# A change to a kernel

A Trainium2 kernel in raw Bass. Each change is traced through the code before it is run; then its result is given, and at the end why.

## The inputs

From the reference program:

~~~python
kernel_name = 'mk_conv_preact_d2_conv_nchw256_r2_a3f990'
~~~

The reference program's inputs, by name, type and shape:

~~~text
x: float32 [4, 128, 96, 96]
L0_conv_qkv_w: float32 [256, 128]
L0_conv_qkv_conv_w: float32 [256, 1, 3, 3]
L0_conv_conv5_w: float32 [128, 1, 3, 3]
L0_conv_conv7_w: float32 [128, 1, 3, 3]
L0_conv_conv9_w: float32 [128, 1, 3, 3]
L0_conv_proj_w: float32 [128, 128]
L0_conv_temperature: float32 [1, 8, 1, 1]
L1_conv_w1: float32 [128, 128, 3, 3]
L1_conv_gamma1: float32 [128]
L1_conv_beta1: float32 [128]
L1_conv_w2: float32 [128, 128, 3, 3]
L1_conv_gamma2: float32 [128]
L1_conv_beta2: float32 [128]
~~~

## The kernel

This version passes the check below. Parts that the changes do not touch are left out, as marked.

~~~python
from contextlib import ExitStack
import numpy as np
import concourse.bass as bass
from concourse import mybir
F32 = mybir.dt.float32
F16 = mybir.dt.float16
BF16 = mybir.dt.bfloat16
ALU = mybir.AluOpType
ACT = mybir.ActivationFunctionType
AX = mybir.AxisListType
ds = bass.ds
NIMG, C, H, W = 4, 128, 96, 96
HW = H * W
HEADS = 8
HD = C // HEADS
GC = 4
NG = C // GC
GPH = HD // GC
SB = 50
S2B = 2 * SB
WP = W + 2
ROWS = 4
CH = ROWS * W
NCH = H // ROWS
KT, KPB = 14, 3
NKB = -(-S2B // KT)
KROWS = 3 * 3 * KT
KCOLS = NKB * KT
MT, MPB, RUN = 7, 3, 4
NMB = -(-W // MT)
MROWS = 3 * 6 * MT
MCOLS = NMB * MT
EDGES = (((0, 0), (SB // RUN, SB % RUN)), (((SB - 2) // RUN, (SB - 2) % RUN), ((S2B - 2) // RUN, (S2B - 2) % RUN)))
PADN = WP * WP
# ... lines 35 to 37 left out
def constants():
# ... lines 39 to 46 left out
    ana = np.zeros((H, S2B), np.float32)
    syn = np.zeros((S2B, H), np.float32)
    for band, (a, s) in enumerate(((dec_lo[::-1], rec_lo[::-1]), (dec_hi[::-1], rec_hi[::-1]))):
        for n in range(SB):
            for t in range(taps):
                if 0 <= 2 * n + t - 4 < H:
                    ana[2 * n + t - 4, band * SB + n] = a[t]
                if 0 <= 2 * n - t + 1 < H:
                    syn[band * SB + n, 2 * n - t + 1] = s[t]
# ... lines 56 to 58 left out
    rows_moved = np.zeros((3, H, KCOLS), np.float32)
    for di in range(3):
        for h in range(H):
            if 0 <= h - di + 1 < H:
                rows_moved[di, h, :S2B] = ana[h - di + 1]
    high = rows_moved.astype(np.float16)
    low = (rows_moved - high.astype(np.float32)).astype(np.float16)
    key_place = np.stack([high, low, high]).transpose(0, 1, 3, 2).reshape(3, 3, NKB, KT, H)
    key_place = key_place.transpose(0, 1, 3, 2, 4).reshape(KROWS, NKB * H)
    key_part = np.repeat(np.array([[1, 0], [1, 0], [0, 1]], np.float32), 3 * KT, axis=0)
    both = np.zeros((2, 3, W, NMB * MT), np.float32)
    for band in range(2):
        for dj in range(3):
            moved = np.zeros((H, SB), np.float32)
            for m in range(SB):
                if 0 <= m + dj - 1 < SB:
                    moved[:, m] = ana[:, band * SB + m + dj - 1]
            both[band, dj, :, :W] = moved.astype(np.float64) @ syn[band * SB:(band + 1) * SB].astype(np.float64)
    high = both.astype(np.float16)
    low = (both - high.astype(np.float32)).astype(np.float16)
    map_place = np.stack([high, low, high]).transpose(0, 1, 2, 4, 3).reshape(3, 6, NMB, MT, W)
    map_place = map_place.transpose(0, 1, 3, 2, 4).reshape(MROWS, NMB * W)
    map_part = np.repeat(np.array([[1, 0], [1, 0], [0, 1]], np.float32), 6 * MT, axis=0)
    project = ana.astype(np.float64).T @ ana.astype(np.float64)
    null_cols = np.zeros((2, 2, 2, 2), np.float32)
    for side, first in enumerate((0, SB - 2)):
        rows = [first, first + 1, SB + first, SB + first + 1]
        null_cols[side] = np.linalg.eigh(project[np.ix_(rows, rows)])[1][:, :2].T.reshape(2, 2, 2)
    group_mean = np.kron(np.eye(NG), np.full((GC, GC), 1.0 / GC)).astype(np.float32)
    first_of_group = np.zeros((C, NG), np.float32)
    first_of_group[np.arange(NG) * GC, np.arange(NG)] = 1
    pick = np.tile(np.concatenate([np.eye(2 * HD), 2 * np.eye(2 * HD)], 1), (RUN, 1)).astype(np.float32)
    return {
        "ana": parts(ana), "key_place": key_place, "key_part": key_part, "map_place": map_place, "map_part": map_part,
        "key_diag": np.tile(np.eye(KT, dtype=np.float16), (9, 1)),
        "map_diag": np.tile(np.eye(MT, dtype=np.float16), (18, 1)), "null_cols": null_cols.reshape(-1),
        "group_mean": group_mean, "first_of_group": first_of_group, "pick": pick,
        "eye16": np.eye(HD, dtype=np.float32), "eye": np.eye(C, dtype=np.float32),
    }
# ... lines 98 to 103 stand in the diff
            return ctx.enter_context(nc.sbuf_tensor(name, shape, dt))
        def sem(name):
            return ctx.enter_context(nc.semaphore(name))
        QCH = 4
        NPC = NCH // QCH
        NBUF = 3
# ... lines 110 to 116 stand in the diff
        wk_t = sb("b1_wk_t", [C, C])
        wk = sb("b1_wk", [C, C])
        wv_t = sb("b1_wv_t", [C, C])
        w_image = sb("b1_w_image", [C, 2, 2, C])
        bias = sb("b1_bias", [C, NIMG, 2])
        key_taps = sb("b1_key_taps", [C, 9])
# ... lines 123 to 130 left out
        bn = sb("b1_bn", [C, STATS, 6])
# ... lines 132 to 134 left out
        psum_k = [ctx.enter_context(nc.psum_tensor(f"b1_pk{i}", [C, 512], F32)) for i in range(NBK)]
        psum_s = ctx.enter_context(nc.psum_tensor("b1_ps", [C, 512], F32))
        psum_t = ctx.enter_context(nc.psum_tensor("b1_pt", [C, 512], F32))
        s_w = sem("b1_weights_in")
        s_raw = sem("b1_raw_taps_in")
        s_x = [[sem(f"b1_x{b}_third_in{k}") for k in range(3)] for b in range(NIMG)]
# ... lines 141 to 156 left out
        s_hi = sem("b1_chunk_copied")
        s_lo = sem("b1_key_chunk_split")
        s_st = [[sem(f"b1_{n}_stored{k}") for k in range(NBUF)] for n in ("keys", "values")]
        s_zs = sem("b1_zero_rows_stored")
        s_zero = sem("b1_zero_row_ready")
        s_pad = sem("b1_pads_zeroed")
# ... lines 163 to 168 stand in the diff
            piece, v, pos = piece_of(k)
            return b * NCH + piece * QCH + pos
# ... lines 171 to 177 stand in the diff
                sp.dma_start(dst[:], src).then_inc(s_w, 16)
            sp.dma_start(query_taps[:], d["query_taps_flat"].rearrange("(c t) -> c t", c=C)).then_inc(s_w, 16)
            for k in (1, 2):
                load_third(0, k)
            for dst, src in ((first, d["first_of_group"]), (p["kraw"], d["key_taps_by_row"]), (p["qraw"], d["query_taps_by_row"]),
                             (p["qpart"], d["map_part"]), (p["kpart"], d["key_part"])):
                sp.dma_start(dst[:], src).then_inc(s_raw, 16)
            for n in range(NIMG * NPC):
                b, piece = n // NPC, n % NPC
# ... lines 187 to 192 stand in the diff
                sp.wait_ge(s_one, NIMG * NPC // NBUF * 16)
            sp.wait_ge(s_us, 16)
        @block.gpsimd
        def _(pool):
            nc.gpsimd.memset(khl[:], 0.0).then_inc(s_pad, 1)
# ... lines 198 to 204 stand in the diff
                count[0] += 1
                ins.then_inc(s_pool, 1)
                pool.wait_ge(s_pool, count[0])
            G = nc.gpsimd
            pool.wait_ge(s_raw, 5 * 16)
            pool.wait_ge(s_scale, 1)
            for raw, scale, n, reps, high, part, out in (
                    (p["kraw"], p["kscale"], KROWS, 3, p["khi"], p["kpart"], p["kparts"]),
                    (p["qraw"], p["qscale"], MROWS, 6, p["qhi"], p["qpart"], p["mparts"])):
                raw_v = raw[:].rearrange("p (c t) -> p c t", c=C)
                wait(G.tensor_tensor(raw_v, raw_v, scale[:].unsqueeze(2).broadcast_to([n, C, reps]), ALU.mult))
                wait(G.tensor_copy(high[:], raw[:]))
                wait(G.tensor_tensor(raw[:], raw[:], high[:], ALU.subtract))
                wait(G.tensor_scalar(high[:], high[:], part[:, 0:1], None, ALU.mult))
                wait(G.tensor_scalar(raw[:], raw[:], part[:, 1:2], None, ALU.mult))
                wait(G.tensor_tensor(out[:], raw[:], high[:], ALU.add))
        @block.vector
        def _(dve):
            count = [0]
            V = nc.vector
            def wait(ins):
                count[0] += 1
                ins.then_inc(s_prep, 1)
# ... lines 228 to 237 left out
            wait(V.reciprocal(wk_inv, wk_max))
            V.tensor_tensor(key_unscale[:], wk_max, key_tap_max, ALU.mult).then_inc(s_ready, 1)
            for k, v in enumerate((key_tap_max, query_tap_max, wk_inv)):
                wait(V.tensor_scalar(placed[:, k, :], eye[:], v, None, ALU.mult))
            dve.sem_inc(s_rows, 1)
            def stats(b, first, last):
# ... lines 244 to 250 stand in the diff
                wait(V.bn_aggr(mv[:], bn[:].rearrange("p a b -> p (a b)")))
                dve.sem_inc(s_mean, 1)
            def deviation(b):
                dve.wait_ge(s_var, b * 2 + 1)
                wait(V.tensor_copy(col[:, 0:1], psum_s[:, 0:1]))
                wait(V.tensor_tensor(col[:, 1:2], mv[:, 0:1], col[:, 0:1], ALU.subtract))
# ... lines 257 to 262 left out
            def image_weights(b):
# ... lines 264 to 270 left out
                for v, w in enumerate((wk_t, wv_t)):
                    wait(V.tensor_scalar(w_image[:, b % 2, v, :], w[:], p["rstd"][:, b:b + 1], None, ALU.mult))
# ... lines 273 to 278 left out
            for k, (n, scale) in enumerate(((KROWS, p["kscale"]), (MROWS, p["qscale"]))):
# ... lines 280 to 287 left out
            for b in range(NIMG):
                for k in range(2 * NCH):
# ... lines 290 to 293 left out
                    g = b * 2 * NCH + k
                    dve.wait_ge(s_hi, g + 1)
                    slot = (b * NPC + piece) % NBUF
                    high, low = (khl[:, slot, pos * ROWS:(pos + 1) * ROWS, q, 1:1 + W] for q in range(2))
                    V.scalar_tensor_tensor(low, psum_k[g % NBK][:, 0:CH].rearrange("p (r c) -> p r c", c=W),
                                           bias[:, b, 0:1], high, ALU.add, ALU.subtract).then_inc(s_lo, 1)
                    if b + 1 < NIMG:
# ... lines 301 to 308 left out
                        if n == NCH - 1:
# ... lines 310 to 319 left out
        def _(act):
            act.wait_ge(s_zero, 1)
            for b in range(NIMG):
                for row in (0, WP - 1):
                    act.dma_start(d["vpad"][:, b * PADN + row * WP:b * PADN + (row + 1) * WP], zero[:]).then_inc(s_zs, 16)
# ... lines 325 to 329 left out
            for b in range(NIMG):
                act.wait_ge(s_bias, b + 1)
                for k in range(2 * NCH):
                    piece, v, pos = piece_of(k)
                    g, n = b * 2 * NCH + k, b * NPC + piece
                    if k == ROOT and b + 1 < NIMG:
                        root(b + 1)
                    if pos == 0 and n >= NBUF:
                        act.wait_ge(s_st[v][n % NBUF], n // NBUF * 16)
                    act.wait_ge(s_mm, g + 1)
                    src = psum_k[g % NBK][:, 0:CH].rearrange("p (r c) -> p r c", c=W)
                    rows = slice(pos * ROWS, (pos + 1) * ROWS)
                    dst = vout[:, n % NBUF, rows, 1:1 + W] if v else khl[:, n % NBUF, rows, 0, 1:1 + W]
                    nc.scalar.activation(dst, src, ACT.Identity, bias=bias[:, b, v:v + 1]).then_inc(s_hi, 1)
                    if v and pos == QCH - 1:
                        act.wait_ge(s_hi, g + 1)
                        at = b * PADN + (WP + piece * QCH * ROWS * WP)
                        act.dma_start(d["vpad"][:, at:at + QCH * ROWS * WP],
                                      vout[:, n % NBUF, :, :].rearrange("p r c -> p (r c)")).then_inc(s_st[1][n % NBUF], 16)
            for s_one in s_st[1]:
                act.wait_ge(s_one, NIMG * NPC // NBUF * 16)
            act.wait_ge(s_zs, NIMG * 2 * 16)
        @block.tensor
        def _(pe):
            def group_sum(b, which):
                pe.wait_ge(s_mean, b * 2 + which + 1)
                src = mv[:, 0:1] if which == 0 else col[:, 2:3]
                nc.tensor.matmul(psum_s[:, 0:1], gmean[:], src, start=True, stop=True).then_inc(s_var, 1)
            def image_bias(b):
                pe.wait_ge(s_wb, b + 1)
                for v, w in enumerate((wk_t, wv_t)):
                    ins = nc.tensor.matmul(psum_s[:, v:v + 1], w[:], p["nmr"][:, b:b + 1], start=True, stop=True)
                ins.then_inc(s_bsum, 1)
# ... lines 363 to 368 left out
            for b in range(NIMG):
                for k in range(2 * NCH):
                    piece, v, pos = piece_of(k)
                    g = b * 2 * NCH + k
# ... lines 373 to 379 left out
                        nc.tensor.matmul(psum_t[:, 0:2 * NIMG * NG], ones[:], spread[:].rearrange("p a b g -> p (a b g)"),
                                         start=True, stop=True).then_inc(s_rsum, 1)
                    if g >= NBK:
                        old_b, old_k = (g - NBK) // (2 * NCH), (g - NBK) % (2 * NCH)
                        if piece_of(old_k)[1]:
                            pe.wait_ge(s_hi, g - NBK + 1)
# ... lines 386 to 392 stand in the diff
        def sb(name, shape, dt=F32):
            return ctx.enter_context(nc.sbuf_tensor(name, shape, dt))
        def sem(name):
# ... lines 396 to 434 stand in the diff
        s_xl = sem("b2_x_lo")
        s_rm = sem("b2_map_taps_spread")
        s_rk = sem("b2_key_taps_spread")
        s_pe = sem("b2_job_summed")
        s_hi = sem("b2_job_hi_copied")
        s_dve = sem("b2_job_split")
# ... lines 441 to 450 left out
        NTK = -(-NKB // KPB)
        NTM = -(-NMB // MPB)
# ... lines 453 to 466 left out
        for c, kinds in enumerate(SLOTS):
            for kind in kinds.split():
                if kind == "tk":
                    jobs.append((kind, next(tk_jobs), 0))
                elif kind == "mq":
                    jobs.append((kind, next(mq_jobs), 0))
                else:
                    jobs.append((kind, (c - LAG[kind]) % GC, int(c < LAG[kind])))
            row_end.append(len(jobs) - 1)
        J = len(jobs)
        assert J == 3 * GC + NTM + NTK
        at = {(kind, c): n for n, (kind, c, old) in enumerate(jobs)}
        assert at["u", GC - 1] < at["mq", 0]
# ... lines 480 to 497 left out
        def vhalf(slot, half):
            return vacc[:, slot % 2, half * HALF * W:(half + 1) * HALF * W]
        LOOPS = (NG - 2 * GPH) // PAIR
        assert PEEL + LOOPS * PAIR + GPH == NG
        TAIL = LEAD + (NG - 1) * J + count(J - 1, LAST)
# ... lines 503 to 526 stand in the diff
                slot = k % 2
# ... lines 528 to 537 stand in the diff
                if ahead:
                    load_slab((i + 2) * (SLAB * WP) + image * (2 * WP), slot)
            def store_gram(head):
                sp.wait_ge(s_gout, head * GPARTS + (GPARTS + 1))
                sp.sem_inc(s_carry, 1)
                for r in range(RUN):
                    rows = slice(r * 2 * HD, (r + 1) * 2 * HD)
                    sp.dma_start(d["gram"][rows, ds(head * (NIMG * 4 * HD), NIMG * 4 * HD)].rearrange("f (b e) -> f b e", b=NIMG),
                                 gout[r::RUN, :, r, :]).then_inc(s_gst, 16)
                sp.dma_start(d["gcor"][:, ds(head * (NIMG * HD), NIMG * HD)], gcor[:]).then_inc(s_gst, 16)
# ... lines 548 to 559 left out
            for slot in range(2):
                sp.wait_ge(s_xin[slot], NG // 2 * LOAD)
                sp.wait_ge(s_kin[slot], NG // 2 * LOAD)
# ... lines 563 to 566 left out
        def _(pool):
            for t in ya:
                nc.gpsimd.memset(t[:], 0.0).then_inc(s_z, 1)
            pool.wait_ge(s_z, 2)
            def low_x(i, slot, part):
                pool.wait_ge(s_xh, i * 2 + (part + 1))
                for im in range(2 * part, 2 * part + 2):
                    nc.gpsimd.tensor_tensor(xh[1][:, slot, im, :, :].rearrange("h c w -> h (c w)"),
                                            xraw[:, slot, im * GC * W:(im + 1) * GC * W],
                                            xh[0][:, slot, im, :, :].rearrange("h c w -> h (c w)"),
                                            ALU.subtract).then_inc(s_xl, 1)
            def spread_taps(i, slot):
                for r, diag, parts, n, signal in ((rm, map_diag, p["mparts"], NM, s_rm),
                                                  (rk, key_diag, p["kparts"], GC * 3, s_rk)):
                    rows, _, _, cols = r.shape
                    nc.gpsimd.tensor_tensor(r[:, slot, :, :], parts[:, ds(i * n, n)].unsqueeze(2).broadcast_to([rows, n, cols]),
                                            diag[:].unsqueeze(1).broadcast_to([rows, n, cols]), ALU.mult).then_inc(signal, 1)
# ... lines 584 to 589 left out
            def null_products(head, side):
# ... lines 591 to 593 left out
                for j in range(2):
                    nc.gpsimd.tensor_tensor(
                        eprod[:, side * 2 + j, :, :].rearrange("p s (n r) -> p s n r", r=2),
# ... lines 597 to 599 left out
            def null_adds(head):
                pool.wait_ge(s_estep, head * ESTEPS + 8)
                pool.sem_inc(s_carry, 1)
                for side in range(2):
                    nc.gpsimd.tensor_tensor(esum[:, side * 2:side * 2 + 2, :], esum[:, side * 2:side * 2 + 2, :],
                                            eprod[:, side * 2:side * 2 + 2, 1, :], ALU.add).then_inc(s_estep, 1)
# ... lines 606 to 610 left out
            def edges(head, parity, i, j, part):
                if j == 0:
                    if part == 0:
                        wait_done(pool, i, at["u", GC - 1], MID)
# ... lines 615 to 630 left out
            def body(k, i, how, head=None):
                if how != LAST and not (isinstance(i, int) and i + 2 >= NG):
                    pool.wait_ge(s_pe, i * J + LEAD)
# ... lines 634 to 643 left out
            pool.wait_ge(s_c, 7 * 16)
# ... lines 645 to 666 left out
        def target(n, part, k):
            kind, c, old = jobs[n]
# ... lines 669 to 677 left out
        def built(kind, j, part, slot, b):
            wide, per, total, dst, n = {"mq": (MT, MPB, NMB, tm, NM), "tk": (KT, KPB, NKB, tk, GC * 3)}[kind]
            nb = min(per, total - j * per)
            return (dst[part][:, slot, :, j * per * wide:(j * per + nb) * wide].rearrange("p m (b o) -> p b m o", o=wide),
                    b[0:W, 0:nb * n * wide].rearrange("p (b m o) -> p b m o", b=nb, m=n))
# ... lines 683 to 687 left out
        lead = [("tk", j) for j in range(NTK)] + [("mq", j) for j in range(NTM)]
        @block.scalar
        def _(act):
            act.wait_ge(s_z, 2)
            act.wait_ge(s_c, 7 * 16)
            def normalise(i, slot, loads, im):
                if im == 0:
                    act.wait_ge(s_xin[slot], loads * LOAD)
                piece = xraw[:, slot, im * GC * W:(im + 1) * GC * W]
                nc.scalar.activation(piece, piece, ACT.Identity,
                                     bias=p["row_stats"][0:H, ds(i + (NIMG * NG + im * NG), 1)],
                                     scale=p["row_stats"][0:H, ds(i + im * NG, 1)]).then_inc(s_xn, 1)
            def high_x(i, slot, part):
                act.wait_ge(s_xn, i * NIMG + (2 * part + 2))
                nc.scalar.copy(xh[0][:, slot, 2 * part:2 * part + 2, :, :].rearrange("h b c w -> h (b c w)"),
                               xraw[:, slot, 2 * part * GC * W:(2 * part + 2) * GC * W]).then_inc(s_xh, 1)
            def product(out, slot, half, t):
                src = vin[:, slot, :].rearrange("p (r c) -> p r c", c=WP)[:, half * HALF:(half + 1) * HALF, t:t + W]
                return nc.scalar.activation(out.rearrange("p (r c) -> p r c", c=W), src, ACT.Copy, scale=vtaps[:, t:t + 1])
# ... lines 707 to 717 left out
            def copy_gram(head, e):
# ... lines 719 to 721 left out
                if e < GPARTS - 1:
                    ins = nc.scalar.copy(gout[:, 2 * e:2 * e + 2, :, :].rearrange("p b r f -> p b f r"),
                                         gbank[:].rearrange("p (b f r) -> p b f r", b=2, r=RUN))
                else:
                    ins = nc.scalar.copy(gcor[:], gbank[0:HD, 0:NIMG * HD])
                ins.then_inc(s_gout, 1)
            def body(k, i, pairs, how, gram=None):
                for n, (kind, c, old) in enumerate(jobs):
# ... lines 730 to 742 left out
                    act.wait_ge(s_pe, i * J + (count(n, how) + LEAD))
                    nc.scalar.copy(*target(n, 0, k)).then_inc(s_hi, 1)
                    if gram is not None and n - 1 in [-1] + row_end and chunk(k, n) in COPY_AT:
                        copy_gram(gram, COPY_AT.index(chunk(k, n)))
            act.sem_inc(s_gout, 1)
            for im in range(NIMG):
# ... lines 749 to 760 stand in the diff
                body(i, i, 0, MID)
            with act.Fori(0, LOOPS) as hh:
                for k in range(PAIR):
                    body(PEEL + k, hh * PAIR + (PEEL + k), hh * (PAIR // 2), MID, hh * 2 + k // GPH)
            for i in range(NG - GPH, NG):
                body(i, i, 0, LAST if i + 1 == NG else MID, HEADS - 2)
            act.wait_ge(s_pe, TAIL + 1)
            nc.scalar.copy(*target(at["u", GC - 1], 0, NG)).then_inc(s_hi, 1)
# ... lines 769 to 771 left out
        def _(dve):
# ... lines 773 to 776 left out
            dve.wait_ge(s_c, 7 * 16)
            def tap(k, i, m, last):
                slot, half, t = k % 2, m // TAPS, m % TAPS + 3
                src = vin[:, slot, :].rearrange("p (r c) -> p r c", c=WP)[:, half * HALF + t // 3:(half + 1) * HALF + t // 3,
                                                                          t % 3:t % 3 + W]
                src = src.rearrange("p (b r) c -> p b r c", b=2)
                whole = vacc[:, slot, half * HALF * W:(half + 1) * HALF * W].rearrange("p (b r c) -> p b r c", b=2, c=W)
                part = vsum[:, :, 0:HALF // 2 * W].rearrange("p b (r c) -> p b r c", c=W)
# ... lines 785 to 790 left out
                nc.vector.scalar_tensor_tensor(whole if t == 8 else part, src, vtaps[:, t:t + 1], whole if t == 3 else part,
                                               ALU.mult, ALU.add).then_inc(s_tap, 1)
            def low(n, k):
                out, src = target(n, 1, k)
                high, _ = target(n, 0, k)
                nc.vector.tensor_tensor(out, src, high, ALU.subtract).then_inc(s_dve, 1)
            def body(k, i, pairs, how):
                m = 0
                for n in range(J):
                    if active(n, how):
                        dve.wait_ge(s_hi, i * J + (count(n, how) + LEAD))
# ... lines 802 to 805 left out
                assert m == 2 * TAPS, m
            for m, (kind, j) in enumerate(lead):
                dve.wait_ge(s_hi, m + 1)
                (out, src), (high, _) = (built(kind, j, part, 0, bank[m % NB]) for part in (1, 0))
                nc.vector.tensor_tensor(out, src, high, ALU.subtract).then_inc(s_dve, 1)
# ... lines 811 to 819 left out
            dve.wait_ge(s_hi, TAIL + 1)
            low(at["u", GC - 1], NG)
        @block.tensor
        def _(pe):
            pe.wait_ge(s_c, 7 * 16)
# ... lines 825 to 828 left out
            def build(kind, j, b, slot):
                wide, per, total, n, place, r = {"mq": (MT, MPB, NMB, NM, map_place, rm),
                                                 "tk": (KT, KPB, NKB, GC * 3, key_place, rk)}[kind]
                for m in range(min(per, total - j * per)):
                    blk = j * per + m
                    ins = nc.tensor.matmul(b[0:W, m * n * wide:(m + 1) * n * wide], place[:, blk * W:(blk + 1) * W],
                                           r[:, slot, :, :].rearrange("p n o -> p (n o)"), start=True, stop=True)
                ins.then_inc(s_pe, 1)
            def run(n, k):
                kind, c, old = jobs[n]
# ... lines 839 to 841 left out
                if kind == "s1":
                    for im in range(NIMG):
                        ins = three(b[0:W, im * S2B:(im + 1) * S2B], xh[0][:, slot, im, c, :], xh[1][:, slot, im, c, :],
                                    ana[:, 0:S2B], ana[:, S2B:], True, True)
                elif kind == "kg":
                    for im in range(NIMG):
                        for dj in range(3):
                            keys = [kt[:, slot, im * GC + c, q, dj:dj + W] for q in range(2)]
                            taps = [t[:, slot, c * 3 + dj, 0:S2B] for t in tk]
                            ins = three(b[0:W, im * S2B:(im + 1) * S2B], keys[0], keys[1], taps[0], taps[1],
                                        dj == 0, dj == 2)
                elif kind == "u":
                    out = b[0:W, 0:NIMG * S2B].rearrange("p (b s w) -> p b s w", b=NIMG, s=2)
                    for s in range(2):
                        for di in range(3):
# ... lines 857 to 859 left out
                            ins = three(out[:, :, s, :], tm[0][:, slot, t, 0:W], tm[1][:, slot, t, 0:W], mov[0], mov[1],
                                        di == 0, di == 2)
                ins.then_inc(s_pe, 1)
            def gram_part(head, parity, e, first, last):
                if first == 0:
                    pe.wait_ge(s_gout, head * GPARTS + (e + 1))
                for n, (im, blk) in list(enumerate(units[e]))[first:last]:
                    half = im % 2 * (4 * HD * RUN)
                    f = feat[:, parity, im, blk, :, :].rearrange("w f r -> w (f r)")
                    ins = nc.tensor.matmul(gbank[:, half:half + 4 * HD * RUN], f[:, 0:2 * HD * RUN], f,
                                           start=(blk == 0), stop=(blk == S2B // RUN - 1))
                    if n == len(units[e]) - 1:
                        ins.then_inc(s_gram, 1)
            def gram_null(head):
                pe.wait_ge(s_edge, head + 1)
                pe.wait_ge(s_gout, head * GPARTS + GPARTS)
                for im in range(NIMG):
                    for a in range(4):
                        f = enull[:, a, im * HD:(im + 1) * HD]
                        ins = nc.tensor.matmul(gbank[0:HD, im * HD:(im + 1) * HD], f, f, start=(a == 0), stop=(a == 3))
                ins.then_inc(s_gram, 1)
            before = {"u": "s1"}
            def body(k, i, pairs, how, gram=None):
# ... lines 883 to 890 left out
                for n, (kind, c, old) in enumerate(jobs):
                    if active(n, how):
# ... lines 893 to 898 left out
                        if kind == "kg" and c == 0:
                            pe.wait_ge(s_kin[k % 2], pairs * LOAD + (k // 2 + 1) * LOAD)
# ... lines 901 to 906 left out
                        if kind in builds:
                            if c == 0:
                                pe.wait_ge(s_rk if kind == "tk" else s_rm, i + 2)
# ... lines 910 to 928 left out
            for m, (kind, j) in enumerate(lead):
                if m >= NB:
                    pe.wait_ge(s_dve, m - NB + 1)
# ... lines 932 to 949 left out
def block_attention(nc, d, p):
    with ExitStack() as ctx:
        def sb(name, shape, dt=F32):
            return ctx.enter_context(nc.sbuf_tensor(name, shape, dt))
        def sem(name):
            return ctx.enter_context(nc.semaphore(name))
        HI = HEADS * NIMG
# ... lines 957 to 960 left out
        gcor = sb("b3_gcor", [HD, HI, HD])
# ... lines 962 to 977 left out
        ps = ctx.enter_context(nc.psum_tensor("b3_ps", [C, 512], F32))
        pk = ctx.enter_context(nc.psum_tensor("b3_pk", [C, 512], F32))
        pn = ctx.enter_context(nc.psum_tensor("b3_pn", [C, 512], F32))
        pp = ctx.enter_context(nc.psum_tensor("b3_pp", [C, 512], F32))
# ... lines 982 to 992 left out
        def _(sp):
            sp.dma_start(gram[:].rearrange("p n k e -> p (n k e)"), d["gram"]).then_inc(s_g, 16)
            sp.dma_start(gcor[:].rearrange("p n e -> p (n e)"), d["gcor"]).then_inc(s_g, 16)
# ... lines 996 to 1002 left out
            for dst, src in small:
                sp.dma_start(dst, src).then_inc(s_in, 16)
            for dst, src in large:
                sp.dma_start(dst, src).then_inc(s_win, 16)
            sp.dma_start(p["xs"][:, 0, :], d["x_c"][:, 0, :]).then_inc(p["s_x0"], 16)
# ... lines 1008 to 1013 left out
        def _(dve):
            count = [0]
            def step(ins):
                count[0] += 1
                ins.then_inc(s_v, 1)
# ... lines 1019 to 1081 left out
        def _(pe):
            pe.wait_ge(s_in, NSMALL * 16)
            pe.wait_ge(s_g, 32)
            def rows(bank, sel, one, two, last, stop=True):
# ... lines 1086 to 1089 left out
            rows(pk, HD, 1, 3, 3 * HD).then_inc(s_p, 1)
            rows(ps, 0, 1, 3, 0, False)
            for n in range(HI):
                ins = nc.tensor.matmul(ps[0:HD, n * HD:(n + 1) * HD], gram[:, n, 2, :], pick[:, HD:2 * HD],
                                       start=False, stop=(n == HI - 1))
            ins.then_inc(s_p, 1)
# ... lines 1096 to 1099 left out
            for im in range(NIMG):
                ins = nc.tensor.matmul(pp[:, im * C:(im + 1) * C], abd[:, im, :], proj_t[:], start=True, stop=True)
            ins.then_inc(s_p, 1)
def block_convolutions(nc, d, p):
    with ExitStack() as ctx:
        def sb(name, shape, dt=F32):
            return ctx.enter_context(nc.sbuf_tensor(name, shape, dt))
        def sem(name):
            return ctx.enter_context(nc.semaphore(name))
# ... lines 1109 to 1113 left out
        NPC = 8
        FQ = HW // NPC
        back = sb("b4_back", [C, 5, FQ])
        NR = 8
        NP = H // NR
        bn = sb("b4_bn", [C, NCH, 6])
# ... lines 1120 to 1130 left out
        RC = VSLOTS * VP
        RND = NCH // RC
        NBK = 3
        pbank = [ctx.enter_context(nc.psum_tensor(f"b4_proj_bank{i}", [C, 512], F32)) for i in range(NBK)]
        cbank = [ctx.enter_context(nc.psum_tensor(f"b4_conv_bank{i}", [C, 512], F32)) for i in range(NBK)]
        psum_g = [ctx.enter_context(nc.psum_tensor(f"b4_group_{n}", [C, 512], F32)) for n in ("mean", "var")]
        s_c = sem("b4_constants_in")
        s_z = sem("b4_pads_zeroed")
        s_v = [sem(f"b4_values_in{k}") for k in range(VSLOTS)]
        s_x = [sem(f"b4_x_in{b}") for b in (1, 2, 3)]
# ... lines 1141 to 1155 left out
        s_back = [sem(f"b4_x1_back{k}") for k in range(2 * NPC)]
        s_out = [sem(f"b4_out_stored{k}") for k in range(NPC * NIMG)]
# ... lines 1158 to 1163 left out
        early = {(0, q): back[:, q, :] for q in range(5)}
# ... lines 1165 to 1172 left out
        def _(sp):
            sp.dma_start(gmean[:], d["group_mean"]).then_inc(s_c, 16)
# ... lines 1175 to 1186 left out
            for s_one in s_out:
                sp.wait_ge(s_one, 16)
        @block.gpsimd
        def _(pool):
            nc.gpsimd.memset(sg[:], 0.0).then_inc(s_z, 1)
            def load_x(b):
                with pool.Fori(0, RND) as r:
                    piece = ds(r * (RC * CH), RC * CH)
                    pool.dma_start(xs[:, b % 2, piece], d["x_c"][:, b, piece]).then_inc(s_x[b - 1], 16)
                    pool.wait_ge(s_x[b - 1], r * 16 + 16)
                    pool.sem_inc(s_carry, 1)
            load_x(1)
            for b in range(2):
                with pool.Fori(0, RND) as r:
                    pool.wait_ge(s_x1, r * RC + (b * NCH + RC + NBK))
# ... lines 1202 to 1209 left out
            pool.wait_ge(s_pm, NIMG * NCH)
            for b, q in list(early) + late:
                if (b, q) in late:
                    pool.wait_ge(s_out[pieces.index((b + 2, q))], 16)
                pool.dma_start(x1_of(b, q), d["x1"][:, b, q * FQ:(q + 1) * FQ]).then_inc(s_back[b * NPC + q], 16)
        @block.scalar
        def _(act):
            act.wait_ge(s_z, 1)
            def root(n, dst, src):
                act.wait_ge(s_sq, n)
                nc.scalar.activation(dst, src, ACT.Sqrt).then_inc(s_sqd, 1)
            def sign(src, nth, r, **affine):
                if nth:
                    act.wait_ge(s_cm, (nth - 1) * NCH + min(NCH, ((r + 1) * NR + 1) // ROWS + 1))
# ... lines 1224 to 1230 left out
            def copy(nth, k, r=None):
                b = nth % NIMG
                if r is None:
                    act.wait_ge(s_cm, nth * NCH + k + 1)
                    dst = y[:, b, k * CH:(k + 1) * CH]
                else:
                    act.wait_ge(s_cm, r * RC + (nth * NCH + k + 1))
                    dst = y[:, b, ds(r * (RC * CH) + k * CH, CH)]
                nc.scalar.copy(dst, cbank[k % NBK][:, 0:CH]).then_inc(s_y, 1)
# ... lines 1240 to 1287 left out
        def _(dve):
            V = nc.vector
            steps = [0]
            def step(ins):
                steps[0] += 1
                ins.then_inc(s_step, 1)
# ... lines 1294 to 1302 left out
            def add_x(b, r, k):
                dve.wait_ge(s_pm, r * RC + (b * NCH + k + 1))
                xc = xs[:, b % 2, ds(r * (RC * CH) + k * CH, CH)]
                V.tensor_tensor(xc, pbank[k % NBK][:, 0:CH], xc, ALU.add).then_inc(s_x1, 1)
            def x1_stats(b, r, k):
                dve.wait_ge(s_x1, r * RC + (b * NCH + k + 1 + NBK))
                V.bn_stats(bn[:, ds(r * RC + k, 1), :].rearrange("p o s -> p (o s)"),
                           xs[:, b % 2, ds(r * (RC * CH) + k * CH, CH)]).then_inc(s_bn, 1)
            def y_stats(nth, r, k):
                b = nth % NIMG
                dve.wait_ge(s_y, r * RC + (nth * NCH + k + 1 + NBK))
                V.bn_stats(bny[:, ds(r * RC + (b * NCH + k), 1), :].rearrange("p o s -> p (o s)"),
                           y[:, b, ds(r * (RC * CH) + k * CH, CH)]).then_inc(s_bn, 1)
# ... lines 1316 to 1338 left out
            dve.sem_inc(s_x1, NBK)
            dve.sem_inc(s_y, NBK)
            dve.wait_ge(s_c, 16)
# ... lines 1342 to 1350 left out
            for b in range(NIMG - 1):
                dve.wait_ge(s_x[b], RND * 16)
# ... lines 1353 to 1370 left out
            dve.wait_ge(s_bn, 2 * NIMG * NCH)
# ... lines 1372 to 1382 left out
            dve.wait_ge(s_bn, 3 * NIMG * NCH)
# ... lines 1384 to 1386 left out
            for n, (b, q) in enumerate(pieces):
                if b < 2:
                    dve.wait_ge(s_back[b * NPC + q], 16)
# ... lines 1390 to 1393 left out
        def _(pe):
            pe.wait_ge(s_c, 16)
# ... lines 1396 to 1398 left out
            def project(b, r, k):
                pe.wait_ge(s_x1, r * RC + (b * NCH + k + 1))
# ... lines 1401 to 1405 left out
            def sign_conv(nth, r, k):
                pe.wait_ge(s_y, r * RC + (nth * NCH + k + 1))
                rows = (k * ROWS + ROWS + 1 + NR - 1) // NR
                if isinstance(r, int):
                    pe.wait_ge(s_sg, nth * NP + min(NP, r * RC * ROWS // NR + rows))
                else:
                    pe.wait_ge(s_sg, r * (RC * ROWS // NR) + (nth * NP + rows))
                for t in range(9):
                    ins = nc.tensor.matmul(cbank[k % NBK][:, 0:CH].rearrange("p (r c) -> p r c", c=W),
                                           p["wsign"][nth // NIMG][:, t * C:(t + 1) * C],
                                           padded(sg[:])[:, ds(r * (RC * ROWS) + (k * ROWS + t // 3), ROWS), t % 3:t % 3 + W],
                                           start=(t == 0), stop=(t == 8))
                ins.then_inc(s_cm, 1)
# ... lines 1419 to 1442 left out
def build(nc, a, out):
    def scratch(name, shape, dt=F32):
        return nc.dram_tensor(name, shape, dt, kind="Internal").ap()
    d = dict(a)
    keys = scratch("keys_scratch", (NIMG, C, H, 2 * WP), F16)
    d["vpad"] = scratch("value_projection_scratch", (C, NIMG * PADN))
    d["values"] = scratch("values_scratch", (C, NIMG * HW))
    d["x1"] = scratch("x1_scratch", (C, 2, HW))
    d["key_unscale"] = scratch("key_unscale_scratch", (C, 1))
    d["x_c"] = a["x"].rearrange("b c h w -> c b (h w)")
    d["x_rows"] = a["x"].rearrange("b c h w -> h b c w")
    d["keys_c"] = keys.rearrange("b c h w -> c b (h w)")
    d["keys_rows"] = keys.rearrange("b c h w -> h b c w")
    d["out"] = out.rearrange("b c h w -> c b (h w)")
    with ExitStack() as ctx:
        def sb(name, shape, dt=F32):
            return ctx.enter_context(nc.sbuf_tensor(name, shape, dt))
        p = {n: sb(n, shape) for n, shape in (("rstd", [C, NIMG]), ("nmr", [C, NIMG]), ("alpha", [C, 2]),
                                              ("gamma", [C, 2]), ("beta", [C, 2]))}
        with ExitStack() as two:
# ... lines 1463 to 1468 stand in the diff
                    p[n] = one.enter_context(nc.sbuf_tensor(n, shape, F32))
                p["khi"] = one.enter_context(nc.sbuf_tensor("khi", [KROWS, C * 3], F16))
                p["qhi"] = one.enter_context(nc.sbuf_tensor("qhi", [MROWS, C * 6], F16))
                block_stats_and_projections(nc, d, p)
            d["gram"] = scratch("gram_scratch", (2 * HD * RUN, HEADS * NIMG * 4 * HD))
            d["gcor"] = scratch("gram_null_scratch", (HD, HEADS * NIMG * HD))
# ... lines 1475 to 1477 left out
        p["xs"] = sb("xs", [C, 2, HW])
        p["s_x0"] = ctx.enter_context(nc.semaphore("first_image_in"))
        block_attention(nc, d, p)
        block_convolutions(nc, d, p)
def kernel(x, L0_conv_qkv_w, L0_conv_qkv_conv_w, L0_conv_conv5_w, L0_conv_conv7_w, L0_conv_conv9_w,
# ... lines 1483 to 1490 left out
    arrays = {
        "x": A(x), "wk": qkv[:C], "wk_t": qkv[:C].T, "wv_t": qkv[C:].T,
        "key_taps": taps[:C].reshape(C, 9),
        "key_taps_by_row": np.tile(np.repeat(taps[:C].transpose(1, 0, 2).reshape(3, -1), KT, axis=0), (3, 1)),
        "value_taps": taps[C:].reshape(C, 9),
        "query_taps_flat": np.concatenate([t.reshape(C, 9) for t in (c5, c7, c9)], 1).reshape(-1),
        "query_taps_by_row": np.tile(np.repeat(by_row.transpose(0, 4, 1, 2, 3).reshape(6, -1), MT, axis=0), (3, 1)),
# ... lines 1498 to 1505 left out
    ins, aps = {}, {}
    for name, v in arrays.items():
        v = np.ascontiguousarray(v)
        ins[f"in_{name}"] = v
        aps[name] = nc.dram_tensor(f"in_{name}", v.shape, mybir.dt.from_np(v.dtype), kind="ExternalInput").ap()
    out = nc.dram_tensor("out", (NIMG, C, H, W), F32, kind="ExternalOutput").ap()
    build(nc, aps, out)
    r = run_bass_kernel_spmd(nc, [ins], core_ids=[0])
    return r.results[0]["out"]
~~~

## The check

Each version is built for the chip and then run in the instruction-level simulator with its race detector on. The run must end, and the outputs must be finite and agree with the reference within bounds. A version can fail by a data race, a semaphore race, a deadlock, NaN or inf, wrong values, a read of memory that it has not written, or a refusal by the build. The simulator fills memory that was never written with NaN and refuses most reads of bytes that still belong to an earlier tile.

## Change 1, to the kernel above

~~~diff
--- before.py
+++ after.py
@@ -98,6 +98,27 @@
 def small_weight_scale(nc, wait, dst, raw):
     wait(nc.vector.tensor_reduce(dst, raw, AX.X, ALU.max, apply_absolute_value=True))
     wait(nc.vector.tensor_scalar(dst, dst, GUARD, None, ALU.max))
+EARLY = {"xraw": (H, 2 * GC * NIMG * W, F32), "kt": (H, 2 * GC * NIMG * 2 * WP, F16), "ana": (H, 2 * S2B, F16),
+         "map_place": (MROWS, NMB * W, F16), "key_place": (KROWS, NKB * H, F16), "vtaps": (C, 9, F32),
+         "null_cols": (W, 16, F32), "map_diag": (MROWS, MT, F16), "key_diag": (KROWS, KT, F16),
+         "eprod": (W, 8 * NIMG * HD * 2, F32), "ya_h": (W, 4 * NIMG * (SB + 2), F16),
+         "rm": (MROWS, 2 * GC * 6 * MT, F16), "rk": (KROWS, 2 * GC * 3 * KT, F16)}
+def early_tiles(p):
+    tiles, at = {}, 0
+    for name, (rows, n, dt) in EARLY.items():
+        wide = n if dt == F32 else -(-n // 2)
+        part = p["x_first"][0:rows, at:at + wide]
+        tiles[name] = part if dt == F32 else part.bitcast(F16)[:, 0:n]
+        at += wide
+    assert at <= HW, at
+    return tiles
+def load_x_rows(sp, d, early, im, i, slot, signal):
+    raw = early["xraw"].rearrange("h (s n) -> h s n", s=2)
+    sp.dma_start(raw[:, slot, im * GC * W:(im + 1) * GC * W].rearrange("h (c w) -> h c w", c=GC),
+                 d["x_rows"][:, im, ds(i * GC, GC), :]).then_inc(signal, 16)
+def load_key_rows(sp, d, early, im, i, slot, signal):
+    kt = early["kt"].rearrange("h (s c n) -> h s c n", s=2, c=GC * NIMG)
+    sp.dma_start(kt[:, slot, im * GC:(im + 1) * GC, :], d["keys_rows"][:, im, ds(i * GC, GC), :]).then_inc(signal, 16)
 def block_stats_and_projections(nc, d, p):
     with ExitStack() as ctx:
         def sb(name, shape, dt=F32):
@@ -110,7 +131,7 @@
         NBK = 6
         THIRD = HW // 3
         STATS = 18
-        x = sb("b1_x", [C, NIMG, HW])
+        x = sb("b1_x", [C, NIMG - 1, HW])
         khl = sb("b1_khl", [C, NBUF, QCH * ROWS, 2, WP], F16)
         vout = sb("b1_vout", [C, NBUF, QCH * ROWS, WP])
         zero = sb("b1_zero", [C, WP])
@@ -163,6 +184,8 @@
         block = ctx.enter_context(nc.Block())
         MEAN_SUM, VAR_SUM, ROOT, BIAS = 22, 30, 36, 47
         SPREAD = 12
+        def image(b):
+            return x[:, b - 1, :] if b else p["x_first"][:]
         def piece_of(k):
             return k // (2 * QCH), k // QCH % 2, k % QCH
         def key_chunk(b, k):
@@ -171,7 +194,7 @@
         @block.sync
         def _(sp):
             def load_third(b, k):
-                sp.dma_start(x[:, b, k * THIRD:(k + 1) * THIRD], d["x_c"][:, b, k * THIRD:(k + 1) * THIRD]).then_inc(s_x[b][k], 16)
+                sp.dma_start(image(b)[:, k * THIRD:(k + 1) * THIRD], d["x_c"][:, b, k * THIRD:(k + 1) * THIRD]).then_inc(s_x[b][k], 16)
             load_third(0, 0)
             for dst, src in ((wk, d["wk"]), (key_taps, d["key_taps"]), (eye, d["eye"]), (wk_t, d["wk_t"]),
                              (gmean, d["group_mean"]), (wv_t, d["wv_t"])):
@@ -187,6 +210,22 @@
                 sp.wait_ge(s_lo, QCH * (n + 1))
                 sp.dma_start(d["keys_c"][:, b, piece * QCH * ROWS * 2 * WP:(piece + 1) * QCH * ROWS * 2 * WP],
                              khl[:, n % NBUF, :, :, :].rearrange("p r s c -> p (r s c)")).then_inc(s_st[0][n % NBUF], 16)
+                if n == NPC:
+                    sp.wait_ge(s_hi, 2 * NCH)
+                    early = early_tiles(p)
+                    for name in ("ana", "map_place", "key_place", "map_diag", "key_diag"):
+                        sp.dma_start(early[name], d[name]).then_inc(p["s_c"], 16)
+                    sp.dma_start(early["vtaps"], d["value_taps"]).then_inc(p["s_c"], 16)
+                    sp.dma_start(early["null_cols"], d["null_cols"].partition_broadcast(W)).then_inc(p["s_c"], 16)
+                    for i in range(2):
+                        for im in range(NIMG):
+                            load_x_rows(sp, d, early, im, i, i, p["s_xin"][i])
+                if n == (NIMG - 1) * NPC:
+                    for s_one in s_st[0]:
+                        sp.wait_ge(s_one, (NIMG - 1) * NPC // NBUF * 16)
+                    for i in range(2):
+                        for im in range(NIMG - 1):
+                            load_key_rows(sp, d, early, im, i, i, p["s_kin"][i])
             sp.wait_ge(s_ready, 1)
             sp.dma_start(d["key_unscale"], key_unscale[:]).then_inc(s_us, 16)
             for s_one in s_st[0]:
@@ -198,7 +237,7 @@
             pool.wait_ge(s_x[0][2], 16)
             for b in range(1, NIMG):
                 for k in range(3):
-                    pool.dma_start(x[:, b, k * THIRD:(k + 1) * THIRD],
+                    pool.dma_start(image(b)[:, k * THIRD:(k + 1) * THIRD],
                                    d["x_c"][:, b, k * THIRD:(k + 1) * THIRD]).then_inc(s_x[b][k], 16)
             count = [0]
             def wait(ins):
@@ -244,7 +283,7 @@
                 for k in range(first, last):
                     if k % 6 == 0:
                         dve.wait_ge(s_x[b][k // 6], 16)
-                    ins = V.bn_stats(bn[:, k, :], x[:, b, k * 512:(k + 1) * 512])
+                    ins = V.bn_stats(bn[:, k, :], image(b)[:, k * 512:(k + 1) * 512])
                 if last < STATS:
                     return
                 wait(ins)
@@ -386,7 +425,7 @@
                         else:
                             pe.wait_ge(s_lo, key_chunk(old_b, old_k) + 1)
                     at = (piece * QCH + pos) * CH
-                    nc.tensor.matmul(psum_k[g % NBK][:, 0:CH], w_image[:, b % 2, v, :], x[:, b, at:at + CH],
+                    nc.tensor.matmul(psum_k[g % NBK][:, 0:CH], w_image[:, b % 2, v, :], image(b)[:, at:at + CH],
                                      start=True, stop=True).then_inc(s_mm, 1)
 def block_grams(nc, d, p):
     with ExitStack() as ctx:
@@ -396,39 +435,35 @@
             return ctx.enter_context(nc.semaphore(name))
         CI = GC * NIMG
         NM = GC * 6
-        xraw = sb("b2_xraw", [H, 2, CI * W])
+        early = early_tiles(p)
+        xraw = early["xraw"].rearrange("h (s n) -> h s n", s=2)
         xh = [sb(f"b2_x{s}", [H, 2, NIMG, GC, W], F16) for s in "hl"]
-        kt = sb("b2_kt", [H, 2, CI, 2, WP], F16)
-        ya = [sb(f"b2_y{s}", [W, 2, NIMG * 2, SB + 2], F16) for s in "hl"]
+        kt = early["kt"].rearrange("h (s c q w) -> h s c q w", s=2, c=CI, q=2)
+        ya = [early["ya_h"].rearrange("w (r n s) -> w r n s", r=2, n=NIMG * 2), sb("b2_yl", [W, 2, NIMG * 2, SB + 2], F16)]
         tm = [sb(f"b2_tm{s}", [W, 2, NM, MCOLS], F16) for s in "hl"]
         tk = [sb(f"b2_tk{s}", [H, 2, GC * 3, KCOLS], F16) for s in "hl"]
-        rm = sb("b2_rm", [MROWS, 2, NM, MT], F16)
-        rk = sb("b2_rk", [KROWS, 2, GC * 3, KT], F16)
+        rm = early["rm"].rearrange("p (s n o) -> p s n o", s=2, n=NM)
+        rk = early["rk"].rearrange("p (s n o) -> p s n o", s=2, n=GC * 3)
         feat = sb("b2_feat", [W, 2, NIMG, S2B // RUN, 4 * HD, RUN], F16)
         edge = sb("b2_edge", [W, 2, 2, NIMG, HD, 2])
-        eprod = sb("b2_eprod", [W, 4, 2, NIMG * HD * 2])
+        eprod = early["eprod"].rearrange("w (a s n) -> w a s n", a=4, s=2)
         esum = eprod[:, :, 0, :]
         enull = edge[:].rearrange("p a s b e r -> p (a s b e r)")[:, 0:4 * NIMG * HD].rearrange("p (a n) -> p a n", a=4)
         vin = sb("b2_vin", [C, 2, (SLAB + 2) * WP])
         vacc = sb("b2_vacc", [C, 2, SLAB * W])
-        vtaps = sb("b2_vtaps", [C, 9])
+        vtaps = early["vtaps"]
         gout = sb("b2_gout", [2 * HD * RUN, NIMG, RUN, 4 * HD])
         gcor = sb("b2_gcor", [HD, NIMG * HD])
-        ana = sb("b2_ana", [H, 2 * S2B], F16)
-        map_place = sb("b2_map_place", [MROWS, NMB * W], F16)
-        map_diag = sb("b2_map_diag", [MROWS, MT], F16)
-        key_place = sb("b2_key_place", [KROWS, NKB * H], F16)
-        key_diag = sb("b2_key_diag", [KROWS, KT], F16)
-        null_cols = sb("b2_null", [W, 4, 2, 2])
+        ana, map_place, map_diag, key_place, key_diag = (early[n] for n in ("ana", "map_place", "map_diag", "key_place", "key_diag"))
+        null_cols = early["null_cols"].rearrange("w (a s r) -> w a s r", a=4, s=2)
         NB = 5
         HALF = SLAB // 2
         bank = [ctx.enter_context(nc.psum_tensor(f"b2_bank{i}", [C, 512], F32)) for i in range(NB)]
         gbank = ctx.enter_context(nc.psum_tensor("b2_gram", [C, 512], F32))
         vsum = ctx.enter_context(nc.psum_tensor("b2_value_sum", [C, 2, 512], F32))
-        s_c = sem("b2_constants_in")
+        s_c = p["s_c"]
         s_z = sem("b2_pads_zeroed")
-        s_xin = [sem(f"b2_x_rows_in{k}") for k in range(2)]
-        s_kin = [sem(f"b2_key_rows_in{k}") for k in range(2)]
+        s_xin, s_kin = p["s_xin"], p["s_kin"]
         s_vin = [sem(f"b2_value_slab_in{k}") for k in range(2)]
         s_xn = sem("b2_x_normalised")
         s_xh = sem("b2_x_hi")
@@ -503,24 +538,10 @@
         block = ctx.enter_context(nc.Block())
         @block.sync
         def _(sp):
-            for dst, src in ((ana, d["ana"]), (map_place, d["map_place"]), (key_place, d["key_place"]),
-                             (map_diag, d["map_diag"]), (key_diag, d["key_diag"]), (vtaps, d["value_taps"])):
-                sp.dma_start(dst[:], src).then_inc(s_c, 16)
-            sp.dma_start(null_cols[:].rearrange("p a b c -> p (a b c)"),
-                         d["null_cols"].partition_broadcast(W)).then_inc(s_c, 16)
-            def load_rows(raw, rows, signal, i, slot):
-                for im in range(NIMG):
-                    sp.dma_start(raw[:, slot, im * GC * W:(im + 1) * GC * W].rearrange("h (c w) -> h c w", c=GC),
-                                 rows[:, im, ds(i * GC, GC), :]).then_inc(signal[slot], 16)
-            def load_keys(i, slot):
-                for im in range(NIMG):
-                    sp.dma_start(kt[:, slot, im * GC:(im + 1) * GC, :, :].rearrange("h c s w -> h c (s w)"),
-                                 d["keys_rows"][:, im, ds(i * GC, GC), :]).then_inc(s_kin[slot], 16)
             def load_slab(start, slot):
                 sp.dma_start(vin[:, slot, :], d["vpad"][:, ds(start, (SLAB + 2) * WP)]).then_inc(s_vin[slot], 16)
             for i in range(2):
-                load_rows(xraw, d["x_rows"], s_xin, i, i)
-                load_keys(i, i)
+                load_key_rows(sp, d, early, NIMG - 1, i, i, s_kin[i])
             for i in range(2):
                 load_slab(i * SLAB * WP, i)
             def body(k, i, image, ahead):
@@ -528,10 +549,12 @@
                 if ahead:
                     sp.wait_ge(s_xl, i * NIMG + NIMG)
                     sp.sem_inc(s_carry, 1)
-                    load_rows(xraw, d["x_rows"], s_xin, i + 2, slot)
+                    for im in range(NIMG):
+                        load_x_rows(sp, d, early, im, i + 2, slot, s_xin[slot])
                     sp.wait_ge(s_pe, i * J + (count(at["kg", GC - 1], FIRST if k == 0 else MID) + LEAD))
                     sp.sem_inc(s_carry, 1)
-                    load_keys(i + 2, slot)
+                    for im in range(NIMG):
+                        load_key_rows(sp, d, early, im, i + 2, slot, s_kin[slot])
                 sp.wait_ge(s_tap, i * (2 * TAPS) + 2 * TAPS)
                 sp.sem_inc(s_carry, 1)
                 sp.dma_start(d["values"][:, ds(i * (SLAB * W), SLAB * W)], vacc[:, slot, :]).then_inc(s_vst[slot], 16)
@@ -749,12 +772,12 @@
                 normalise(0, 0, 1, im)
             for part in range(2):
                 high_x(0, 0, part)
+            for m, (kind, j) in enumerate(lead):
+                act.wait_ge(s_pe, m + 1)
+                nc.scalar.copy(*built(kind, j, 0, 0, bank[m % NB])).then_inc(s_hi, 1)
             first_tap(0, 0, 1)
             for t in (1, 2):
                 tap_product(0, 0, 0, t, False)
-            for m, (kind, j) in enumerate(lead):
-                act.wait_ge(s_pe, m + 1)
-                nc.scalar.copy(*built(kind, j, 0, 0, bank[m % NB])).then_inc(s_hi, 1)
             body(0, 0, 0, FIRST)
             level(act, s_hi)
             for i in range(1, PEEL):
@@ -1463,6 +1486,10 @@
             p["row_stats"] = two.enter_context(nc.sbuf_tensor("row_stats", [C, 2 * NIMG * NG], F32))
             p["kparts"] = two.enter_context(nc.sbuf_tensor("kparts", [KROWS, C * 3], F16))
             p["mparts"] = two.enter_context(nc.sbuf_tensor("mparts", [MROWS, C * 6], F16))
+            p["x_first"] = two.enter_context(nc.sbuf_tensor("x_first", [C, HW], F32))
+            p["s_c"] = two.enter_context(nc.semaphore("gram_constants_in"))
+            p["s_xin"] = [two.enter_context(nc.semaphore(f"gram_x_rows_in{k}")) for k in range(2)]
+            p["s_kin"] = [two.enter_context(nc.semaphore(f"gram_key_rows_in{k}")) for k in range(2)]
             with ExitStack() as one:
                 for n, shape in (("kraw", [KROWS, C * 3]), ("qraw", [MROWS, C * 6]), ("kscale", [KROWS, C]), ("qscale", [MROWS, C]),
                                  ("qpart", [MROWS, 2]), ("kpart", [KROWS, 2])):
~~~

### Trace

1. The diff, in order.
 - New `EARLY`, `early_tiles`, `load_x_rows` and `load_key_rows`: views into `p["x_first"]`, plus DMA helpers.
 - Block 1: `x` shrinks to `NIMG - 1` images. `image(b)` maps image 0 to `x_first`. `load_third`, the Pool loads, `bn_stats` and the chunk matmul use it.
 - Block 1 SP: at `n == NPC` it loads seven constants and the x rows (`s_c`, `s_xin`). At `n == (NIMG - 1) * NPC` it loads the key rows of images 0 to 2 (`s_kin`).
 - Block 2: thirteen tiles become views. `s_c`, `s_xin` and `s_kin` come from `p`. SP loads only image 3's key rows at the start, and its loop loads go through the helpers.
 - Block 2 ACT: the `lead` copies move ahead of `first_tap` and two `tap_product` calls.
 - `build`: `x_first` and five semaphores are allocated in `two`.

2. Do the views fit and stay disjoint? In 4-byte words: xraw 2·4·4·96 = 3072; kt 6272/2 = 3136, end 6208; ana 100, 6308; map_place 14·96/2 = 672, 6980; key_place 8·96/2 = 384, 7364; vtaps 9, 7373; null_cols 16, 7389; map_diag 4, 7393; key_diag 7, 7400; eprod 1024, 8424; ya_h 416, 8840; rm 336/2 = 168, 9008; rk 168, 9176. HW is 9216, so the assert holds, and `at += wide` keeps them disjoint.

3. Are the views legal operands? Every view starts at partition 0 and on a 4-byte word, which meets the Trainium skill's SBUF rule that an operand start at a multiple of its element size. Dim 0 is still one row per partition, and later dims stay inside the row. The splits multiply out: kt 2·16·2·98 = 6272, rm 2·24·7 = 336, rk 2·12·14 = 336, eprod 4·2·128 = 1024, ya_h 2·2·8·52 = 1664 halves against `4 * NIMG * (SB + 2)` = 832.

4. That last figure needs correcting. `ya` is shaped `[W, 2, NIMG * 2, SB + 2]` = 2·8·52 = 832, with `r=2, n=8`, so s = 52. The extra factor 2 in step 3 was an arithmetic slip; 832 halves are 416 words, as in step 2.

5. Space. Block 1 loses 36864 B from `x` and gains 36864 B in `x_first`. Block 2 gains 36864 B and drops 12288 + 12544 + 1664 + 672 + 672 + 4096 + 36 + 400 + 2688 + 14 + 1536 + 28 + 64 = 36702 B, so it grows by 162 B before padding. Some tiles of block 2 are left out, so its total cannot be formed; the growth is small.

6. Can the n = 6 loads overwrite image 0 while it is still read? SP does `sp.wait_ge(s_hi, 2 * NCH)`, which is 48. ACT's 48th increment follows `act.wait_ge(s_mm, g + 1)` at g = 47, so all 48 matmuls of image 0 have completed. TensorE matmuls complete in program order. The other reader is `bn_stats`. Only the last of its 18 is passed to `wait(ins)`, and the earlier ones on the same strict FIFO queue precede it. `bn_aggr`, the group sums and the bias follow, and ACT begins image 0 only after `act.wait_ge(s_bias, b + 1)`. The chain `bn_stats`, bias, ACT, `s_hi`, SP closes both readers.

7. Can that wait hang? Before it, SP passed `s_lo` ≥ 4·7 = 28. The 28th key chunk is image 1, piece 0, pos 3, g = 51, and DVE waited for `s_hi` ≥ 52 there. The value is already at least 52.

8. At n = 18, are the key rows in DRAM when read? Stores 0 to 17 cover images 0, 1 and 2, six per slot. The wait is 18 // 3 · 16 = 96 on each `s_st[0]`. For slots 1 and 2 exactly six stores have been issued (1 to 16 and 2 to 17), so 96 means all have landed.

9. Slot 0 has seven stores issued by then, the seventh being n = 18, stored just above. Could its early increments meet the 96 in place of store 15's? The Trainium skill's DMA page warns of exactly that with two DMAs in flight on one semaphore. ACT, before writing slot 0 for n = 18, did `act.wait_ge(s_st[v][n % NBUF], n // NBUF * 16)`, that is 96. Its copies lead to `s_lo` = 76, which SP awaited before issuing store 18. Store 15 was therefore complete before store 18 started, and the new wait is already met. No other increment can stand in.

10. Do later stores collide with those reads? Stores 18 to 23 write `keys_c[:, 3, ...]`; the loads read `im` 0 to 2. Image 3 is loaded in block 2, after SP's closing waits of 8·16 = 128 on each slot. The destination `kt` shares no byte with the n = 6 loads, and SP already passed the image 0 fence. SP's DMAs need no further help to complete, so the wait does not stall the store loop for good.

11. Counts across the block boundary. `s_c` gets 5 + 1 + 1 = 7 DMAs, and Pool, ACT, DVE and PE wait for 7·16. `s_xin[i]` gets four increments of 16 from block 1. `s_kin[i]` gets three there and one from `load_key_rows(sp, d, early, NIMG - 1, i, i, s_kin[i])`. The removed code gave four per slot, so the users' `LOAD` counts hold. The semaphores live in `two`, as does `x_first`, so the exit of block 1 frees neither while DMAs are in flight.

12. Are bytes read under the new names before being written? `ya` is still memset for both halves (`for t in ya`, `s_z` 2). `rm` and `rk` are written by `spread_taps`, which signals `s_rm` and `s_rk`. `eprod` is written by `null_products` before the adds. Loaded views sit behind `s_c`, `s_xin` or `s_kin`. Loads for i + 2 keep their fences on `s_xl` and `s_pe`.

13. Does moving the lead copies create a cycle? ACT's lead copy needs `s_pe` m + 1. PE needs constants, spread taps and, from m = 5, `s_dve`. DVE's lead needs `s_hi` m + 1 and stands before DVE's loop work. Pool's `low_x` needs `s_xh`, which `high_x(0, 0, part)` still raises ahead of the lead. The value taps now start later; their bodies, and lines 811 to 819, are left out. In the printed order DVE runs its lead before its taps, so nothing visible in the lead waits on a tap. The increments of `s_hi` keep their order.

14. Weighing. The riskiest new access is the DMA into `x_first` at n = 6. It is closed by `sp.wait_ge(s_hi, 2 * NCH)` through ACT's `s_mm` and `s_bias` waits. The slot 0 wait at n = 18 is closed by ACT's slot-reuse wait. Residual risk lies in omitted lines (the tap helpers, the block 2 total, any unseen reader of `x`). The forecast is that the version passes.

Verdict before the run: it passes the check (chance of passing: 87 in 100).

### Result

The version was refused by the build.

~~~text
AssertionError: ran out of SBUF while allocating tensor b2_gcor (dt.float32[16, 64]); need 256B, have 224B (base=229120, top=229344)
  line 1539, in kernel: build(nc, aps, out)
  line 1502, in build: block_grams(nc, d, p)
  line 456, in block_grams: gcor = sb("b2_gcor", [HD, NIMG * HD])
  line 433, in sb: return ctx.enter_context(nc.sbuf_tensor(name, shape, dt))
~~~

## Trying a fix

The message says `b2_gcor`, `[HD, NIMG * HD]` = 64 fp32 or 256 B per partition, starts at 229120 with the top at 229344: 224 B remain, 32 too few. `p["x_first"]` adds 36864 B to block 2. Step 5 counts 36702 B dropped; rounding each tile to 32 B, likely the allocator's unit, makes it 36768, so growth is 96 B. Earlier, block 2's last tile then ended at 229280, with 64 B spare. The line allocating `x_first` sets this off.

A repair must free at least 32 B during block 2. `x_first` has only 40 words unused, too few for `gcor`. The five tensors `rstd`, `nmr`, `alpha`, `gamma`, `beta` hold 14 words but likely take 160 B; one shared tensor takes 64, recovering the 96 B without touching any load.

~~~diff
--- before.py
+++ after.py
@@ -1481,6 +1481,8 @@
         def sb(name, shape, dt=F32):
             return ctx.enter_context(nc.sbuf_tensor(name, shape, dt))
-        p = {n: sb(n, shape) for n, shape in (("rstd", [C, NIMG]), ("nmr", [C, NIMG]), ("alpha", [C, 2]),
-                                              ("gamma", [C, 2]), ("beta", [C, 2]))}
+        per_channel = sb("per_channel", [C, 2 * NIMG + 6])
+        p = {n: per_channel[:, at:at + wide] for n, at, wide in (
+            ("rstd", 0, NIMG), ("nmr", NIMG, NIMG), ("alpha", 2 * NIMG, 2),
+            ("gamma", 2 * NIMG + 2, 2), ("beta", 2 * NIMG + 4, 2))}
         with ExitStack() as two:
             p["row_stats"] = two.enter_context(nc.sbuf_tensor("row_stats", [C, 2 * NIMG * NG], F32))
~~~

With 32 B rounding, `b2_gcor` starts at 229024 and ends at 229280, where block 2's last tile ended before the change, so block 2 still fits. The five views are disjoint and word-aligned, and the printed uses slice them as before. Left-out uses of `alpha`, `gamma` and `beta` likely slice too; one that needs a tensor handle would fail. The refusal may also hide a race in the early loads, though their fences appear closed. Passing is favoured. Chance of passing: 83 in 100.

The patched version passed the check.

The run confirms that the shared `per_channel` tensor frees enough bytes: the build now ends and the check passes, though the patched version was not run on a chip. It does not confirm the rounding to 32 B or the predicted addresses, which no message printed. That the left-out uses of `alpha`, `gamma` and `beta` slice was a guess; the pass shows only that none of them needs a tensor handle. The patch cures the shortage and gives up no early load and no part of the change.

## Why change 1 failed

What decides is a sum over lifetimes: every tensor still live counts toward the one SBUF limit, so a buffer kept from block 1 must fit beside all of block 2. Before the change image 0 lay in `b1_x`, whose bytes came free when block 1 ended.

On a chip. The build refuses this version, so no program exists and nothing reaches a chip.

The trace in hindsight. Step 5 went wrong in "its total cannot be formed", though the growth is small, as it says. The `sb` calls of `block_grams` up to `gcor`, where the build stopped, are printed in the diff, and so are the tiles of `two`; the five small ones that `build` allocates before it are printed in the kernel. SLAB is 12, since 32 stores of `SLAB * W` fill `NIMG * HW`.

The sum, on a rounding to 32 B, is 172512 B for block 2 and 40352 B for what is live around it, 212864 B in all. The Trainium skill's SBUF page leaves 224 KiB less 16 KiB of scratch, 212992 B per partition, so at most 128 B were free by that page. On the same rounding the message shows 160 B less than that page's count allows, 32 B of it at the top. The exact verdict needed those 160 B, which only the message shows, but so thin a margin should have made refusal a leading risk in the forecast.

Step 3's figure of 1664 halves was wrong and step 4 corrected it. The sums of step 2 recount correctly. The patched version keeps the ordering that steps 6 to 10 examined.

To carry over. When a change extends a buffer's life into a later block, even where that block's tiles become views into it, add up everything live during that block, in rounded bytes, against the limit. A growth of about 100 B decides the case if the kernel was already within 100 B of the top.
